# A change to a kernel

A Trainium2 kernel in raw Bass. Each change is traced through the code before it is run; then its result is given, and at the end why.

## The inputs

From the reference program:

~~~python
kernel_name = 'mk_perceiver_d2_seqx_r8_8bb12e'
~~~

The reference program's inputs, by name, type and shape:

~~~text
x: float32 [2, 128, 256]
ctx_512: float32 [2, 2048, 64]
L0_xattn_Wq: float32 [256, 256]
L0_xattn_Wkv_expand: float32 [512, 64]
L0_xattn_Wout: float32 [256, 256]
L0_attn_W_qkvz: float32 [12288, 256]
L0_attn_W_ba: float32 [64, 256]
L0_attn_conv_w: float32 [8192, 4]
L0_attn_dt_bias: float32 [32]
L0_attn_A_log: float32 [32]
L0_attn_norm_w: float32 [128]
L0_attn_W_out: float32 [256, 4096]
L0_ffn_w1: float32 [1024, 256]
L0_ffn_w2: float32 [256, 1024]
L1_xattn_Wq: float32 [2048, 256]
L1_xattn_w_kc_q: float32 [16, 128, 192]
L1_xattn_w_kc_kv: float32 [16, 128, 64]
L1_xattn_W_qr: float32 [16, 192, 64]
L1_xattn_W_kr: float32 [16, 64, 64]
L1_xattn_Wo: float32 [256, 2048]
L1_attn_W_kv_down: float32 [256, 64]
L1_attn_W_k_nope: float32 [64, 512]
L1_attn_W_k_rope: float32 [64, 256]
L1_attn_W_v: float32 [64, 512]
L1_attn_W_q_down: float32 [256, 192]
L1_attn_W_q_nope: float32 [192, 2048]
L1_attn_W_q_rope: float32 [192, 1024]
L1_attn_W_o: float32 [2048, 256]
L1_ffn_Wg: float32 [8, 256]
L1_ffn_W1: float32 [896, 256]
L1_ffn_W2: float32 [256, 896]
L1_ffn_W3: float32 [896, 256]
L1_ffn_A1: float32 [8, 32, 256]
L1_ffn_B1: float32 [8, 896, 32]
L1_ffn_A2: float32 [8, 32, 896]
L1_ffn_B2: float32 [8, 256, 32]
L1_ffn_A3: float32 [8, 32, 256]
L1_ffn_B3: float32 [8, 896, 32]
~~~

## The kernel

This version passes the check below. Parts that the changes do not touch are left out, as marked.

~~~python
from contextlib import ExitStack
import concourse.bass as bass
from concourse import mybir
F32 = mybir.dt.float32
BF16 = mybir.dt.bfloat16
U32 = mybir.dt.uint32
ALU = mybir.AluOpType
ACT = mybir.ActivationFunctionType
AX = mybir.AxisListType.X
P = 128
B = 2
D = 256
DC = D // P
TOK = B * P
CTX = 2048
LAT = 64
# ... lines 17 to 25 left out
X_H, X_K, X_CQ, X_R = 16, 128, 192, 64
XQ = X_CQ // 2
KT = CTX // P
# ... lines 29 to 47 left out
        self.eng, self.sem, self.n, self.at, self.per = eng, sem, 0, None, 0
# ... lines 49 to 52 left out
    def enter(self, i, first, per):
        self.at, self.per, self.start = i, per, self.n
        self.n -= first * per
        self.shift = first * per
    def leave(self, turns):
        used = self.n + self.shift - self.start
        assert used == self.per, used
        self.n, self.at = self.start + self.per * turns, None
def build(nc, a, upto=6):
    ctx = ExitStack()
    def sem(name):
        return ctx.enter_context(nc.semaphore(name))
    def sb(name, shape, dt=F32):
        return ctx.enter_context(nc.sbuf_tensor(name, shape, dt))
    with ctx:
        bk = [ctx.enter_context(nc.psum_tensor(f"bank{i}", [P, 512], F32))[:] for i in range(4)]
        scores = ctx.enter_context(nc.psum_tensor("scores", [P, 4, 512], F32))
        bk += [scores[:, i, :] for i in range(4)]
        X = sb("X", [P, B, D])
        cst = sb("cst", [P, C_ALL])
        xn = sb("xn", [P, B, D])
        xnT = sb("xnT", [P, DC, TOK])
# ... lines 75 to 80 left out
        ident = cst[:, C_ID:C_ID + P]
        env = dict(locals())
        s = dict(
            x_in=sem("x_in"), cst_in=sem("cst_in"), ones_set=sem("ones_set"),
            ln_var=sem("ln_var"), ln_rstd=sem("ln_rstd"), ln_xn=sem("ln_xn"),
# ... lines 86 to 100 left out
            nc.vector.tensor_scalar(veps[:], mv[:, :, 1], 1e-5, None, ALU.add).then_inc(s["ln_var"], 1)
# ... lines 102 to 107 left out
            nc.gpsimd.tensor_tensor(rstd[:], veps[:], mhalf[:, 0:B], ALU.pow).then_inc(s["ln_rstd"], 1)
# ... lines 109 to 118 left out
        env.update(ln_vector=ln_vector, ln_gpsimd=ln_gpsimd, ln_tensor=ln_tensor, ln_scalar=ln_scalar, turned=turned)
        kept, bc = ctx.enter_context(ExitStack()), ctx.enter_context(ExitStack())
        def sb_kept(name, shape, dt=F32):
            return kept.enter_context(nc.sbuf_tensor(name, shape, dt))
        def sb_bc(name, shape, dt=F32):
            return bc.enter_context(nc.sbuf_tensor(name, shape, dt))
        env["w_d"] = early_d(a, sb_kept, sb_bc, sem, nc, env["pool_link"])
# ... lines 126 to 140 left out
            def _(sp):
                sp.dma_start(X[:], a["x"].rearrange("b t d -> t b d")).then_inc(s["x_in"], 16)
                sp.dma_start(cst[:, 0:C_LV], a["cst"][:, 0:C_LV]).then_inc(s["cst_in"], 16)
                sp.wait_ge(s["x_in"], 16)
                sp.wait_ge(s["cst_in"], 16)
            @block.vector
            def _(dve):
                dve.memset(ones[:], 1.0)
                dve.memset(mhalf[:], -0.5)
# ... lines 150 to 161 left out
                    def _(dve):
                        for used in env["used"]:
                            dve.sem_clear(used)
        with nc.Block() as block:
            @block.sync
            def _(sp):
                sp.dma_start(a["out"].rearrange("b t d -> t b d"), X[:]).then_inc(s["out_done"], 16)
                sp.wait_ge(s["out_done"], 16)
def stage_a(nc, a, env, own):
    X, xnT, bk, ident, cst, s = (env[k] for k in ("X", "xnT", "bk", "ident", "cst", "s"))
    link = env["dve_link"]
    def sb(name, shape, dt=F32):
        return own.enter_context(nc.sbuf_tensor("a_" + name, shape, dt))
    def sem(name):
        env["used"].append(own.enter_context(nc.semaphore("a_" + name)))
        return env["used"][-1]
# ... lines 178 to 180 left out
    wkv = sb("wkv", [LAT, 2 * D])
    wo = sb("wo", [P, DC, D])
# ... lines 183 to 187 left out
    S = sb("S", [P, B, 4, 4, P])
    nmax = sb("nmax", [P, B, 4, 4])
    sums = sb("sums", [P, B, 4, 4])
    rec = sb("rec", [P, B, 4, 4])
    PT = sb("PT", [P, B, 4, 4, P])
# ... lines 193 to 195 left out
    sc_mm, sc_masked, nmax_done, exp_done, tr_mm, tr_cp = (sem(n) for n in "sc_mm sc_masked nmax_done exp_done tr_mm tr_cp".split())
    rec_done, pv_mm, o_cp, ot_mm, ot_cp, y_mm = (sem(n) for n in "rec_done pv_mm o_cp ot_mm ot_cp y_mm".split())
    with nc.Block() as block:
        @block.sync
        def _(sp):
            for t, d in ((ctxT, "a_ctxT"), (wq, "a_wq"), (wkv, "a_wkv"), (wo, "a_wo")):
                sp.dma_start(t[:], a[d]).then_inc(loads, 16)
            env["prefetch"](sp, "a")
        @block.gpsimd
        def _(pool):
            pool.memset(wq_pad[:], 0.0).then_inc(padded, 1)
            pool.memset(wk_pad[:], 0.0).then_inc(padded, 1)
            env["ln_gpsimd"](0)
            pool.wait_ge(padded, 2)
            pool.wait_ge(loads, 64)
            pool.tensor_copy(wk_pad[:, :, 0:A_HD], wkv[:, 0:D].rearrange("p (h e) -> p h e", h=A_H)).then_inc(padded, 1)
            for c in range(DC):
                pool.tensor_copy(wq_pad[:, c, :, 0:A_HD],
                                 wq[:, c, :].rearrange("p (h e) -> p h e", h=A_H)).then_inc(padded, 1)
# ... lines 215 to 317 left out
        wo=[sb(f"b_wo{x}", [P, RATIO, D]) for x in range(2)], wba=sb("b_wba", [P, DC, 2 * G_V]),
        dtb=sb("b_dtb", [P, G_V]), alog=sb("b_alog", [P, G_V]), normw=sb("b_normw", [P, 1]),
        w_in=sem("b_w_in"), small_in=sem("b_small_in"), slab_in=[sem(f"b_slab_in{x}") for x in range(2)],
# ... lines 321 to 332 left out
def stage_b(nc, a, env, own):
    X, xnT, bk, ident, cst, s, mhalf, ones = (env[k] for k in ("X", "xnT", "bk", "ident", "cst", "s", "mhalf", "ones"))
    vlink, plink, alink = env["dve_link"], env["pool_link"], env["act_link"]
# ... lines 336 to 340 left out
    def sb(name, shape, dt=F32):
        return own.enter_context(nc.sbuf_tensor("b_" + name, shape, dt))
    def two(name, shape):
        return [sb(f"{name}{x}", shape) for x in range(2)]
    def sem(name):
        env["used"].append(own.enter_context(nc.semaphore("b_" + name)))
        return env["used"][-1]
    w = env["w_b"]
    slab, wz, wo, wba, dtb, alog, normw = w["slab"], w["wz"], w["wo"], w["wba"], w["dtb"], w["alog"], w["normw"]
    w_in, small_in, slab_in, wz_in, wo_in = w["w_in"], w["small_in"], w["slab_in"], w["wz_in"], w["wo_in"]
# ... lines 351 to 364 left out
    r2, vi = sb("r2", [P, 2, B]), sb("vi", [P, 2, B])
# ... lines 366 to 388 left out
    with nc.Block() as block:
# ... lines 390 to 437 left out
            def body(i, more):
                if more:
                    for x in range(2):
                        pool.wait_ge(y_mm, 12 * i + 2 * LAST - 1 + x)
                        pool.tensor_tensor(T[x][:], I4[:], I4[:], ALU.mult).then_inc(t_reset, 1)
                    norm(i + 1)
                else:
                    env["w_d"]["rotate_latents"]()
                for x in range(2):
                    pool.wait_ge(h_var, 2 * i + x + 1)
                    pool.tensor_tensor(hr[x][:], hv[x][:], mhalf[:, 0:4], ALU.pow).then_inc(h_pow, 1)
# ... lines 449 to 466 left out
            def project(i, x, chunks=range(4)):
                if 0 in chunks:
                    pe.wait_ge(slab_in[x], 16 * i + 16)
                    if x or not isinstance(i, int) or i > 0:
                        pe.wait_ge(pads_cp, 2 * i + x)
                for ch in chunks:
                    for c in range(DC):
                        last = pe.matmul(PJ[ch // 2][:, ch % 2 * TOK:(ch % 2 + 1) * TOK],
                                         slab[x][:, (c * 4 + ch) * P:(c * 4 + ch + 1) * P], xnT[:, c, :],
                                         start=(c == 0), stop=(c == DC - 1))
                if 3 in chunks:
                    last.then_inc(proj_mm, 1)
# ... lines 479 to 738 left out
        def _(dve):
# ... lines 740 to 795 left out
            def keys(i):
# ... lines 797 to 828 left out
            def body(i, more):
# ... lines 830 to 884 left out
def stage_c(nc, a, env, own):
    X, bk, cst, s, xn, mhalf, ones = (env[k] for k in ("X", "bk", "cst", "s", "xn", "mhalf", "ones"))
    link, alink, plink = env["dve_link"], env["act_link"], env["pool_link"]
    FC = C_IN // P
    def sb(name, shape, dt=F32):
        return own.enter_context(nc.sbuf_tensor("c_" + name, shape, dt))
    def sem(name):
        env["used"].append(own.enter_context(nc.semaphore("c_" + name)))
        return env["used"][-1]
    w, w_in = env["w_c"]["w"], env["w_c"]["w_in"]
# ... lines 895 to 903 left out
    xq_done, tr_mm, tr_cp, h_mm, h_done, f_done, y_mm, idb = (sem(n) for n in "xq_done tr_mm tr_cp h_mm h_done f_done y_mm idb".split())
    TOT = [bk[1][:, 0:1], bk[7][:, 0:1]]
    with nc.Block() as block:
        @block.gpsimd
        def _(pool):
            env["ln_gpsimd"](2)
            pool.wait_ge(ss_done, 1)
            pool.tensor_tensor(rn[:, 0, :], ssg[:, 0, :], mhalf[:, 0:B], ALU.pow).then_inc(rn_done, 1)
            for b in range(B):
                pool.wait_ge(ss_done, b + 2)
                pool.tensor_tensor(rn[:, 1, b:b + 1], ssg[:, 1, b:b + 1], mhalf[:, 0:1], ALU.pow).then_inc(rn_done, 1)
        @block.scalar
        def _(act):
# ... lines 917 to 936 left out
        def _(pe):
# ... lines 938 to 956 left out
            for n in range(2):
# ... lines 958 to 961 left out
                last.then_inc(tr_mm, 1)
# ... lines 963 to 968 left out
            last.then_inc(y_mm, 1)
        @block.vector
        def _(dve):
            dve.tensor_copy(identb[:], cst[:, C_ID:C_ID + P]).then_inc(idb, 1)
            env["ln_vector"](2)
            def quantise(k, src, n, first, end, turn):
# ... lines 975 to 977 left out
                dve.wait_ge(rn_done, turn)
                for b in range(first, end):
                    link(dve.tensor_scalar(xs[:, b, 0:n], src[:, b, :], rn[:, k, b:b + 1], float(n) ** 0.5, ALU.mult, ALU.mult))
                link(dve.tensor_reduce(am[:, k, bs], xs[:, bs, 0:n], AX, ALU.max, apply_absolute_value=True))
                link(dve.tensor_scalar(am[:, k, bs], am[:, k, bs], 1e-5, None, ALU.max))
                link(dve.reciprocal(sc[:, k, bs], am[:, k, bs]))
                link(dve.tensor_scalar(sc[:, k, bs], sc[:, k, bs], 127.0, None, ALU.mult))
                for b in range(first, end):
                    link(dve.tensor_scalar(xr[:, b, 0:n], xs[:, b, 0:n], sc[:, k, b:b + 1], ROUND, ALU.mult, ALU.add))
                    link(dve.tensor_scalar(xr[:, b, 0:n], xr[:, b, 0:n], -ROUND, 127.0, ALU.add, ALU.min))
                    dve.tensor_scalar(xq[:, b, 0:n], xr[:, b, 0:n], -128.0, None, ALU.max).then_inc(xq_done, 1)
            def product_scale(k):
                dve.tensor_scalar(f[:, k, :], am[:, k, :], wmean[:, k:k + 1], 1.0 / 127.0, ALU.mult, ALU.mult).then_inc(f_done, 1)
            def quantise_weights(k):
                dve.wait_ge(tot_mm, k + 1)
                link(dve.tensor_scalar(wmean[:, k:k + 1], TOT[k], 1.0 / (C_IN * D), 1e-5, ALU.mult, ALU.max))
                link(dve.reciprocal(wscale[:, k:k + 1], wmean[:, k:k + 1]))
                link(dve.tensor_scalar(wr[k][:], w[k][:], wscale[:, k:k + 1], ROUND, ALU.mult, ALU.add))
                link(dve.tensor_scalar(wr[k][:], wr[k][:], -ROUND, 1.0, ALU.add, ALU.min))
                dve.tensor_scalar(wq[k][:], wr[k][:], -1.0, None, ALU.max).then_inc(wq_done, 1)
            quantise_weights(0)
            quantise(0, xn, D, 0, B, 1)
            product_scale(0)
            quantise_weights(1)
            for b in range(B):
                quantise(1, H, C_IN, b, b + 1, b + 2)
            product_scale(1)
            dve.wait_ge(f_done, 2)
            dve.wait_ge(y_mm, 1)
            for b in range(B):
# ... lines 1008 to 1358 stand in the diff
        wkvd=sb("e_wkvd", [P, DC, LAT]), wqd=sb("e_wqd", [P, DC, E_QR]),
        wkn=sb("e_wkn", [LAT, E_KV * E_NOPE]), wv=sb("e_wv", [LAT, E_KV * E_V]),
        wkr=sb("e_wkr", [LAT, E_KV, 2, 2, E_ROPE]),
        wqn=sb("e_wqn", [QH, 2, E_H * E_NOPE]),
        wqr=sb("e_wqr", [QH, 2, 2, E_H, E_ROPE]),
        wo=sb("e_wo", [P, E_H, D]), w_in=sem("e_w_in"), loads=5 + 2 * 3 + 2 * 3 + 1)
    def load(sp):
        for t, d in ((w["wkvd"], "e_wkvd"), (w["wqd"], "e_wqd"), (w["wkn"], "e_wkn"), (w["wv"], "e_wv"), (w["wqn"], "e_wqn")):
            sp.dma_start(t[:], a[d]).then_inc(w["w_in"], 16)
        kr = a["e_wkr"].rearrange("l (n e) -> l n e", n=E_KV)
        for twice in range(2):
            sp.dma_start(w["wkr"][:, :, 0, twice, :], kr).then_inc(w["w_in"], 16)
            for half in range(2):
                sp.dma_start(w["wkr"][:, :, 1, twice, half * RH:(half + 1) * RH], kr[:, :, (1 - half) * RH:(2 - half) * RH]).then_inc(w["w_in"], 16)
        for c in range(2):
            qr = a["e_wqr"][:, c, :].rearrange("p (h e) -> p h e", h=E_H)
            sp.dma_start(w["wqr"][:, c, 0], qr).then_inc(w["w_in"], 16)
            for half in range(2):
                sp.dma_start(w["wqr"][:, c, 1, :, half * RH:(half + 1) * RH], qr[:, :, (1 - half) * RH:(2 - half) * RH]).then_inc(w["w_in"], 16)
        sp.dma_start(w["wo"][:], a["e_wo"]).then_inc(w["w_in"], 16)
    w["load"] = load
    return w
def stage_e(nc, a, env, own):
    X, xnT, bk, ident, cst, s = (env[k] for k in ("X", "xnT", "bk", "ident", "cst", "s"))
    link = env["dve_link"]
    QH, RH = E_QR // 2, E_ROPE // 2
    NP = E_REP // 2
    def sb(name, shape, dt=F32):
        return own.enter_context(nc.sbuf_tensor("e_" + name, shape, dt))
    def two(name, shape):
        return [sb(f"{name}{x}", shape) for x in range(2)]
    def sem(name):
        env["used"].append(own.enter_context(nc.semaphore("e_" + name)))
        return env["used"][-1]
    w = env["w_e"]
    wkvd, wqd, wkn, wv, wkr, wqn, wqr, wo, w_in = w["wkvd"], w["wqd"], w["wkn"], w["wv"], w["wkr"], w["wqn"], w["wqr"], w["wo"], w["w_in"]
# ... lines 1395 to 1399 left out
    r1, r2 = sb("r1", [P, TOK]), sb("r2", [P, TOK])
    S, PT, oT = (two(n, [P, E_REP, P]) for n in ("S", "PT", "oT"))
    nmax, sums, rec = (two(n, [P, E_REP]) for n in ("nmax", "sums", "rec"))
    (kz, c_mm, c_cp, v_mm, v_cp, kn_mm, kr_mm, qn_mm, qr_mm, kn_cp, kr_cp, qn_cp, qr_cp, sc_mm, masked, nmax_done, exp_done,
     rec_done, norm_done, tr_mm, tr_cp, pv_mm, pv_cp, y_mm, x_acc) = (sem(n) for n in (
# ... lines 1405 to 1407 left out
    scale = (E_NOPE + E_ROPE) ** -0.5
    with nc.Block() as block:
        @block.sync
        def _(sp):
            env["prefetch"](sp, "e")
        @block.gpsimd
        def _(pool):
            env["ln_gpsimd"](4)
            for x in range(2):
                for hh in range(2):
                    pool.memset(krT[hh][x][:], 0.0).then_inc(kz, 1)
        @block.tensor
        def _(pe):
# ... lines 1421 to 1433 left out
            def project(n):
# ... lines 1435 to 1463 left out
            for n in range(E_KV):
# ... lines 1465 to 1470 left out
                for b in range(B):
                    if n:
                        pe.wait_ge(pv_cp, B * (n - 1) + b + 1)
                    tok = slice(b * P, (b + 1) * P)
# ... lines 1475 to 1498 left out
        def _(act):
# ... lines 1500 to 1516 left out
            for n in range(E_KV):
                for b in range(B):
                    act.wait_ge(nmax_done, B * n + b + 1)
                    for j in range(E_REP):
                        last = act.activation(S[b][:, j, :], S[b][:, j, :], ACT.Exp, bias=nmax[b][:, j:j + 1],
                                              accum_out=sums[b][:, j:j + 1])
# ... lines 1523 to 1531 left out
        def _(dve):
# ... lines 1533 to 1596 left out
def stage_f(nc, a, env, own):
    X, xnT, bk, ident, cst, s = (env[k] for k in ("X", "xnT", "bk", "ident", "cst", "s"))
    link = env["dve_link"]
# ... lines 1600 to 1602 left out
    def sb(name, shape, dt=F32):
        return own.enter_context(nc.sbuf_tensor("f_" + name, shape, dt))
    def sem(name):
        env["used"].append(own.enter_context(nc.semaphore("f_" + name)))
        return env["used"][-1]
    w = env["w_f"]
    wg, w1, w3, a1, a3, b1, b3, w2, a2, b2, w_in = w["wg"], w["w1"], w["w3"], w["a1"], w["a3"], w["b1"], w["b3"], w["w2"], w["a2"], w["b2"], w["w_in"]
    nm, sums, rs = sb("nm", [P, B]), sb("sums", [P, B]), sb("rs", [P, B])
# ... lines 1611 to 1621 left out
     rw_done, rw_mm, rw_cp, x2_done, x2s_done, a2_mm, a2_done, ams_done, y_mm) = (sem(n) for n in (
         "lg_mm nm_done ex_done mk_done mt_mm mt_cp a_mm am_done base_mm base_cp x1_mm x3_mm h1_done h3_done g_done gated "
         "rw_done rw_mm rw_cp x2_done x2s_done a2_mm a2_done ams_done y_mm").split())
# ... lines 1625 to 1629 left out
        def _(pool):
            env["ln_gpsimd"](5)
# ... lines 1632 to 1784 left out
    for half in range(2):
# ... lines 1786 to 1859 left out
~~~

## The check

Each version is built for the chip and then run in the instruction-level simulator with its race detector on. The run must end, and the outputs must be finite and agree with the reference within bounds. A version can fail by a data race, a semaphore race, a deadlock, NaN or inf, wrong values, a read of memory that it has not written, or a refusal by the build. The simulator fills memory that was never written with NaN and refuses most reads of bytes that still belong to an earlier tile.

## Change 1, to the kernel above

~~~diff
--- before.py
+++ after.py
@@ -1008,351 +1008,353 @@
                 link(dve.scalar_tensor_tensor(X[:, b, :], bk[6][:, b * D:(b + 1) * D], f[:, 1, b:b + 1], X[:, b, :], ALU.mult, ALU.add))
 def early_d(a, sb, sb_bc, sem, nc, link):
     w = dict(
-        KV=sb("d_KV", [P, KT, B, 2, LAT]), w128=[sb(f"d_w128{x}", [P, DC * X_K + X_CQ]) for x in range(2)],
-        w64=[sb(f"d_w64{x}", [X_R, X_CQ + LAT]) for x in range(2)], raw=sb_bc("d_raw", [P, KT, B, LAT]),
+        KV=sb("d_KV", [P, KT, B * LAT + 2]), w128=[sb(f"d_w128{x}", [P, DC * X_K + X_CQ]) for x in range(4)],
+        w64=[sb(f"d_w64{x}", [X_R, X_CQ + LAT]) for x in range(4)], raw=sb_bc("d_raw", [P, KT, B, LAT]),
         swapped=sb_bc("d_swapped", [P, KT, B, LAT]), rope=sb_bc("d_rope", [P, 2, KT, LAT]),
-        raw_in=sem("d_raw_in"), rope_in=sem("d_rope_in"), kv_done=sem("d_kv_done"), w_in=[sem(f"d_w_in{x}") for x in range(2)])
+        raw_in=sem("d_raw_in"), rope_in=sem("d_rope_in"), kv_one=sem("d_kv_one"), kv_done=sem("d_kv_done"),
+        w_in=[sem(f"d_w_in{x}") for x in range(4)])
     def load(sp):
         sp.dma_start(w["raw"][:], a["d_ctx"]).then_inc(w["raw_in"], 16)
         sp.dma_start(w["rope"][:], a["rope"]).then_inc(w["rope_in"], 16)
-        for x in range(2):
+        for x in range(4):
             sp.dma_start(w["w128"][x][:], a["d_w128"][x]).then_inc(w["w_in"][x], 16)
             sp.dma_start(w["w64"][x][:], a["d_w64"][x]).then_inc(w["w_in"][x], 16)
     def rotate_latents():
         HL = LAT // 2
         cos, sin = (w["rope"][:, k].unsqueeze(2).to_broadcast([P, KT, B, LAT]) for k in range(2))
+        for at in (0, B * LAT + 1):
+            nc.gpsimd.memset(w["KV"][:, :, at:at + 1], 1.0).then_inc(w["kv_one"], 1)
         nc.gpsimd.wait_ge(w["raw_in"], 16)
         nc.gpsimd.wait_ge(w["rope_in"], 16)
         nc.gpsimd.tensor_tensor(w["swapped"][:, :, :, 0:HL], w["raw"][:, :, :, HL:LAT], sin[:, :, :, 0:HL], ALU.mult)
         link(nc.gpsimd.tensor_tensor(w["swapped"][:, :, :, HL:LAT], w["raw"][:, :, :, 0:HL], sin[:, :, :, HL:LAT], ALU.mult))
         link(nc.gpsimd.tensor_tensor(w["raw"][:], w["raw"][:], cos, ALU.mult))
-        twice = [w[name][:].rearrange("p t b d -> p (t b) d").unsqueeze(2).to_broadcast([P, KT * B, 2, LAT]) for name in ("raw", "swapped")]
-        nc.gpsimd.tensor_tensor(w["KV"][:].rearrange("p t b h d -> p (t b) h d"), *twice, ALU.add).then_inc(w["kv_done"], 1)
+        nc.gpsimd.wait_ge(w["kv_one"], 2)
+        nc.gpsimd.tensor_tensor(w["KV"][:, :, 1:1 + B * LAT].rearrange("p t (b d) -> p t b d", b=B), w["raw"][:], w["swapped"][:], ALU.add).then_inc(w["kv_done"], 1)
     w.update(load=load, rotate_latents=rotate_latents)
     return w
 def stage_d(nc, a, env, own):
     X, xnT, bk, ident, cst, s, scores = (env[k] for k in ("X", "xnT", "bk", "ident", "cst", "s", "scores"))
-    link, alink = env["dve_link"], env["act_link"]
-    HP = X_H // 2
-    KG = KT // 4
+    link = env["dve_link"]
+    G = X_H // 2
+    STEPS = G * B * 4
+    AHEAD = 10
+    ROWS = LAT + 1
     def sb(name, shape, dt=F32):
         return own.enter_context(nc.sbuf_tensor("d_" + name, shape, dt))
-    def two(name, shape, dt=F32):
-        return [sb(f"{name}{x}", shape, dt) for x in range(2)]
+    def several(name, n, shape):
+        return [sb(f"{name}{x}", shape) for x in range(n)]
     def sem(name):
         env["used"].append(own.enter_context(nc.semaphore("d_" + name)))
         return env["used"][-1]
     KV, w128, w64, w_in = env["w_d"]["KV"], env["w_d"]["w128"], env["w_d"]["w64"], env["w_d"]["w_in"]
-    KHM = two("KHM", [P, CTX], BF16)
-    KLH = two("KLH", [P, CTX], BF16)
-    kh, km, kr = two("kh", [P, 512], BF16), two("km", [P, 512], BF16), two("kr", [P, 512])
-    qh, wc = sb("qh", [P, TOK]), sb("wc", [XQ, 2, P])
-    r1, r2, qr = sb("r1", [XQ, 2, TOK]), sb("r2", [XQ, 2, TOK]), sb("qr", [XQ, 2, TOK])
-    QHH, QMM, QHL = two("QHH", [P, TOK], BF16), two("QMM", [P, TOK], BF16), two("QHL", [P, TOK], BF16)
-    qres = sb("qres", [P, TOK])
-    Pr = two("Pr", [P, CTX])
-    Pt = [sb(f"Pt{g}", [P, 4, P]) for g in range(KG)]
-    nm2, negm, sums, rc = sb("nm2", [P, B, 2]), sb("negm", [P, B]), sb("sums", [P, B]), sb("rc", [P, B])
+    KM = sb("KM", [P, CTX])
+    KA = several("KA", B, [ROWS, CTX])
+    QA, QM = several("QA", 3, [ROWS, B, TOK]), several("QM", 3, [P, TOK])
+    qh, wc = several("qh", 2, [P, TOK]), several("wc", 2, [XQ, 2, LAT])
+    r1, r2, qr = (several(n, 2, [XQ, 2, TOK]) for n in ("r1", "r2", "qr"))
+    PT = several("PT", 2, [P, 4, TOK])
+    nm, negm = sb("nm", [P, 2, B, 2, 4]), sb("negm", [P, 2, B * 2])
+    rec = sb("rec", [P, B, 2])
     ctxc = sb("ctxc", [P, B, X_H * LAT])
     wkv, wo = sb("wkv", [X_K, X_H, LAT]), sb("wo", [P, X_H, D])
-    ccT, wlo = two("ccT", [P, TOK]), sb("wlo", [P, HP, D])
-    tail_in = sem("tail_in")
-    (kvt_mm, kh_done, kr_done, k_high, km_done, k_done, qh_done, f1_mm, f1_cp, f2_mm, rope_done, f3_mm, q_done, sc_mm, max_done, exp_done, rc_done, tr_mm,
-     tr_act, tr_dve, pv_mm, ev_done) = (sem(n) for n in (
-         "kvt_mm kh_done kr_done k_high km_done k_done qh_done f1_mm f1_cp f2_mm rope_done f3_mm q_done sc_mm max_done exp_done rc_done tr_mm "
-         "tr_act tr_dve pv_mm ev_done").split())
-    KB = [bk[0], bk[1], bk[2]]
-    TP, CT, FB = [bk[0], bk[1]], bk[2], bk[3]
-    def pairs(eng, body):
-        body(0, True, False)
-        with eng.Fori(1, HP - 1) as p:
-            body(p, False, False)
-        body(HP - 1, False, True)
+    ccT, wlo = sb("ccT", [P, G, TOK]), sb("wlo", [P, G, D])
+    (tail_in, ka_in, ones_set, kt_mm, kt_cp, f1_mm, f1_cp, f2_mm, rope_mul, rope_done, f3_mm, q_done, mx_mm, mx_done,
+     negm_done, row_mm, row_cp, st_mm, exp_done, pv_mm, rec_done, ev_done, w_mm, w_cp, ct_mm, ct_cp, y_mm) = (sem(n) for n in (
+         "tail_in ka_in ones_set kt_mm kt_cp f1_mm f1_cp f2_mm rope_mul rope_done f3_mm q_done mx_mm mx_done "
+         "negm_done row_mm row_cp st_mm exp_done pv_mm rec_done ev_done w_mm w_cp ct_mm ct_cp y_mm").split())
+    MX, PV, FB = [bk[0], bk[1]], bk[2], bk[3]
+    KB = [bk[4], bk[5], bk[6], bk[0]]
+    ST = [scores[:, 0:2, :].rearrange("p g k -> p (g k)"), scores[:, 2:4, :].rearrange("p g k -> p (g k)")]
+    Y = [bk[4], bk[5]]
+    def front_bank(h):
+        return PV if h in (1, 3) else FB
+    def front_at(n):
+        g, k = n // 8 + 2, n % 8
+        return (2 * g + k // 3, k % 3) if g < G and k < 6 else None
+    def fold_at(n):
+        return {47 + k: k for k in range(7)}.get(n, 7 if n == 55 else None)
+    def turn_at(n):
+        return n - 56 if 56 <= n < 63 else None
     with nc.Block() as block:
         @block.sync
         def _(sp):
+            sp.wait_ge(kt_cp, 4)
+            for b in range(B):
+                sp.dma_start(KA[b][0:LAT, :], KM[b * LAT:(b + 1) * LAT, :]).then_inc(ka_in, 16)
+            def next_weights(h):
+                sp.wait_ge(f2_mm, h - 3)
+                sp.dma_start(w128[h % 4][:], a["d_w128"][h]).then_inc(w_in[h % 4], 16)
+                sp.dma_start(w64[h % 4][:], a["d_w64"][h]).then_inc(w_in[h % 4], 16)
+            for h in range(4, 8):
+                next_weights(h)
             sp.dma_start(wo[:], a["d_wo"]).then_inc(tail_in, 16)
             sp.dma_start(wkv[:], a["d_wkv"]).then_inc(tail_in, 16)
             env["prefetch"](sp, "d")
-            with sp.Fori(0, HP - 1) as p:
-                for x in range(2):
-                    sp.wait_ge(f2_mm, 2 * p + x + 1)
-                    sp.dma_start(w128[x][:], a["d_w128"][bass.ds(2 * p + 2 + x, 1)].rearrange("h p n -> (h p) n")).then_inc(w_in[x], 16)
-                    sp.dma_start(w64[x][:], a["d_w64"][bass.ds(2 * p + 2 + x, 1)].rearrange("h p n -> (h p) n")).then_inc(w_in[x], 16)
+            for h in range(8, X_H):
+                next_weights(h)
         @block.gpsimd
         def _(pool):
+            for b in range(B):
+                pool.memset(KA[b][LAT:ROWS, :], 1.0).then_inc(ones_set, 1)
             env["ln_gpsimd"](3)
+            for h in range(X_H):
+                x = h % 2
+                pool.wait_ge(rope_mul, h + 1)
+                if h >= 2:
+                    pool.wait_ge(f3_mm, h - 1)
+                pool.tensor_tensor(qr[x][:], r1[x][:], r2[x][:], ALU.add).then_inc(rope_done, 1)
         @block.tensor
         def _(pe):
-            def turn_keys(k):
-                if k >= 3:
-                    pe.wait_ge(kr_done, k - 2)
-                    pe.wait_ge(kh_done, k - 2)
+            pe.wait_ge(env["w_d"]["kv_done"], 1)
+            for k in range(4):
                 for j in range(4):
-                    last = pe.transpose(KB[k % 3][:, j * P:(j + 1) * P],
-                                        KV[:, 4 * (k % 4) + j, k // 4].rearrange("p h d -> p (h d)"), ident)
-                last.then_inc(kvt_mm, 1)
-            pe.wait_ge(env["w_d"]["kv_done"], 1)
-            for k in range(3):
-                turn_keys(k)
+                    last = pe.transpose(KB[k][:, j * P:(j + 1) * P], KV[:, 4 * k + j, 1:1 + B * LAT], ident)
+                last.then_inc(kt_mm, 1)
             env["ln_tensor"](3)
             pe.wait_ge(s["ln_xT"], env["turned"](3))
-            def front1(p, x):
-                h = 2 * p + x
-                pe.wait_ge(w_in[x], 32 * p + 32)
-                pe.wait_ge(q_done, h)
+            def front1(h):
+                x, bank = h % 4, front_bank(h)
+                pe.wait_ge(w_in[x], 32 * (h // 4) + 32)
+                if h >= 4:
+                    pe.wait_ge(q_done, h)
+                elif h >= 2:
+                    pe.wait_ge(q_done, h - 1)
                 for c in range(DC):
-                    pe.matmul(FB[:, 0:TOK], w128[x][:, c * X_K:(c + 1) * X_K], xnT[:, c, :], start=(c == 0), stop=(c == DC - 1))
+                    pe.matmul(bank[:, 0:TOK], w128[x][:, c * X_K:(c + 1) * X_K], xnT[:, c, :], start=(c == 0), stop=(c == DC - 1))
                 for half in range(2):
-                    last = pe.matmul(FB[0:XQ, TOK + half * P:TOK + (half + 1) * P].rearrange("p (b d) -> p b d", b=B),
-                                     w64[x][:, half * XQ:(half + 1) * XQ],
-                                     w64[x][:, X_CQ:].unsqueeze(1).to_broadcast([X_R, B, LAT]), start=True, stop=True)
+                    last = pe.matmul(bank[0:XQ, TOK + half * LAT:TOK + (half + 1) * LAT], w64[x][:, half * XQ:(half + 1) * XQ],
+                                     w64[x][:, X_CQ:], start=True, stop=True)
                 last.then_inc(f1_mm, 1)
-            def front2(p, x):
-                pe.wait_ge(f1_cp, 2 * p + x + 1)
+            def front2(h):
+                x, bank = h % 4, front_bank(h)
+                pe.wait_ge(f1_cp, h + 1)
                 for half in range(2):
-                    last = pe.matmul(FB[0:XQ, half * TOK:(half + 1) * TOK], w128[x][:, DC * X_K + half * XQ:DC * X_K + (half + 1) * XQ],
-                                     qh[:], start=True, stop=True)
+                    last = pe.matmul(bank[0:XQ, half * TOK:(half + 1) * TOK], w128[x][:, DC * X_K + half * XQ:DC * X_K + (half + 1) * XQ],
+                                     qh[h % 2][:], start=True, stop=True)
                 last.then_inc(f2_mm, 1)
-            def front3(p, x):
-                pe.wait_ge(rope_done, 2 * p + x + 1)
+            def front3(h):
+                x, bank = h % 2, front_bank(h)
+                pe.wait_ge(rope_done, h + 1)
                 for half in range(2):
-                    last = pe.matmul(FB[:, 0:TOK], wc[:, half, :], qr[:, half, :], start=(half == 0), stop=(half == 1))
+                    pe.matmul(bank[0:LAT, 0:TOK], wc[x][:, half, :], qr[x][:, half, :], start=(half == 0), stop=(half == 1))
+                for half in range(2):
+                    last = pe.matmul(bank[LAT:P, 0:P], wc[x][:, half, :], qr[x][:, half, P:TOK], start=(half == 0), stop=(half == 1))
                 last.then_inc(f3_mm, 1)
-            def turn(m, b, g):
-                if g >= 2:
-                    pe.wait_ge(tr_act, 2 * m + g - 1)
-                elif not (isinstance(m, int) and m == 0):
-                    pe.wait_ge(tr_dve, 2 * m + g - 1)
+            def front(h, part):
+                (front1, front2, front3)[part](h)
+            def maxima(m):
+                g, hh, c = m // 8, m % 8 // 4, m % 4
+                keys, q = slice(c * 512, (c + 1) * 512), slice(hh * P, (hh + 1) * P)
+                pe.wait_ge(q_done, 2 * g + hh + 1)
+                if m:
+                    pe.wait_ge(mx_done, 2 * m - 1)
+                pe.matmul(MX[0], QA[g % 3][0:LAT, 0, q], KM[0:LAT, keys], start=True, stop=True).then_inc(mx_mm, 1)
+                if m:
+                    pe.wait_ge(mx_done, 2 * m)
+                pe.matmul(MX[1], QM[g % 3][LAT:P, q], KM[LAT:P, keys], start=True, stop=True).then_inc(mx_mm, 1)
+            def rows(g):
+                pe.wait_ge(negm_done, g + 1)
+                pe.wait_ge(q_done, min(2 * g + 4, X_H))
+                if g == G - 1:
+                    pe.wait_ge(w_cp, 7)
+                for k in range(2 * B):
+                    last = pe.matmul(FB[LAT:ROWS, k * P:(k + 1) * P], negm[:, g % 2, k:k + 1], ident, start=True, stop=True)
+                last.then_inc(row_mm, 1)
+            def score(n):
+                g, b, t = n // 8, n // 4 % 2, n % 4
+                if n == 0:
+                    pe.wait_ge(ka_in, 16 * B)
+                    pe.wait_ge(ones_set, B)
+                if n % 8 == 0:
+                    pe.wait_ge(row_cp, g + 1)
+                if n >= 2:
+                    pe.wait_ge(exp_done, n - 1)
                 for j in range(4):
-                    at = (4 * g + j) * P
-                    last = pe.transpose(TP[g % 2][:, j * P:(j + 1) * P], Pr[b][:, at:at + P], ident)
-                last.then_inc(tr_mm, 1)
-            def weigh(m, b):
-                pe.wait_ge(ev_done, m)
-                for g in range(KG):
-                    pe.wait_ge(tr_act if g < 2 else tr_dve, 2 * m + g % 2 + 1)
-                    for j in range(4):
-                        t = 4 * g + j
-                        last = pe.matmul(CT[:, 0:LAT], Pt[g][:, j, :], KV[:, t, b, 0, :], start=(t == 0), stop=(t == KT - 1))
-                last.then_inc(pv_mm, 1)
-            front1(0, 0)
-            turn_keys(3)
-            front2(0, 0)
-            turn_keys(4)
-            front3(0, 0)
-            turn_keys(5)
-            def body(p, first, last_pair):
-                for x in range(2):
-                    for b in range(B):
-                        n = 4 * p + 2 * x + b
-                        nxt = (p, 1) if x == 0 else (p + 1, 0)
-                        more = not (last_pair and x == 1)
-                        pe.wait_ge(q_done, 2 * p + x + 1)
-                        pe.wait_ge(exp_done, n)
-                        before = not (first and x == 0 and b == 0)
-                        if first and x == 0 and b == 1:
-                            pe.wait_ge(kr_done, 2 * KG)
-                        if before:
-                            turn(n - 1, 1 - b, 0)
-                            turn(n - 1, 1 - b, 1)
-                        if first and x == 0:
-                            pe.wait_ge(k_done, KG * (b + 1))
-                        tok = slice(b * P, (b + 1) * P)
-                        for g in range(KG):
-                            keys = slice(g * 512, (g + 1) * 512)
-                            pe.matmul(scores[:, g, :], QHH[x][:, tok], KHM[b][:, keys], start=True, stop=False)
-                            pe.matmul(scores[:, g, :], QMM[x][:, tok], KHM[b][:, keys], start=False, stop=False)
-                            pe.matmul(scores[:, g, :], QHL[x][:, tok], KLH[b][:, keys], start=False, stop=True).then_inc(sc_mm, 1)
-                        if first and x == 0 and b == 0:
-                            turn_keys(6)
-                            turn_keys(7)
-                        if before:
-                            turn(n - 1, 1 - b, 2)
-                            turn(n - 1, 1 - b, 3)
-                        if more and b == 0:
-                            front1(*nxt)
-                        if more and b == 1:
-                            front3(*nxt)
-                        if before:
-                            weigh(n - 1, 1 - b)
-                        if more and b == 0:
-                            front2(*nxt)
-            pairs(pe, body)
-            pe.wait_ge(exp_done, 4 * HP)
-            for g in range(KG):
-                turn(4 * HP - 1, 1, g)
-            weigh(4 * HP - 1, 1)
+                    key = (4 * t + j) * P
+                    last = pe.matmul(ST[n % 2][:, j * TOK:(j + 1) * TOK], KA[b][:, key:key + P], QA[g % 3][:, b, :], start=True, stop=True)
+                last.then_inc(st_mm, 1)
+            def weigh(n):
+                g, b, t = n // 8, n // 4 % 2, n % 4
+                pe.wait_ge(exp_done, n + 1)
+                if t == 0 and n:
+                    pe.wait_ge(ev_done, n // 4)
+                for j in range(4):
+                    for hh in range(2):
+                        last = pe.matmul(PV[:, hh * ROWS:(hh + 1) * ROWS], PT[n % 2][:, j, hh * P:(hh + 1) * P], KV[:, 4 * t + j, b * ROWS:(b + 1) * ROWS],
+                                         start=(t + j + hh == 0), stop=(t == 3 and j == 3), skip_group_check=True)
+                if t == 3:
+                    last.then_inc(pv_mm, 1)
+            def fold(k):
+                if k == 0:
+                    pe.wait_ge(tail_in, 32)
+                    pe.wait_ge(row_cp, G - 1)
+                elif k == 7:
+                    pe.wait_ge(row_cp, G)
+                else:
+                    pe.wait_ge(w_cp, k)
+                for hh in range(2):
+                    last = pe.matmul(FB[hh * LAT:(hh + 1) * LAT, 0:D], wkv[:, 2 * k + hh, :], wo[:, 2 * k + hh, :], start=True, stop=True)
+                last.then_inc(w_mm, 1)
+            def turn(k):
+                pe.wait_ge(ev_done, 2 * k + 2)
+                if k:
+                    pe.wait_ge(ct_cp, k)
+                else:
+                    pe.wait_ge(w_cp, G)
+                for b in range(B):
+                    last = pe.transpose(FB[:, b * P:(b + 1) * P], ctxc[:, b, k * P:(k + 1) * P], ident)
+                last.then_inc(ct_mm, 1)
+            def project(k):
+                for b in range(B):
+                    last = pe.matmul(Y[b][:, 0:D], ccT[:, k, b * P:(b + 1) * P], wlo[:, k, :], start=(k == 0), stop=(k == G - 1))
+                if k == G - 1:
+                    last.then_inc(y_mm, 1)
+            pe.wait_ge(kt_cp, 4)
+            front1(0)
+            front1(1)
+            front2(0)
+            front2(1)
+            front3(0)
+            maxima(0)
+            front3(1)
+            front1(2)
+            maxima(1)
+            front1(3)
+            front2(2)
+            maxima(2)
+            front2(3)
+            maxima(3)
+            front3(2)
+            maxima(4)
+            front3(3)
+            for m in range(5, 8):
+                maxima(m)
+            maxima(8)
+            rows(0)
+            maxima(9)
+            score(0)
+            for n in range(STEPS):
+                if n + AHEAD < 8 * G:
+                    maxima(n + AHEAD)
+                if front_at(n):
+                    front(*front_at(n))
+                if fold_at(n) is not None:
+                    fold(fold_at(n))
+                if n % 8 == 6 and n // 8 + 1 < G:
+                    rows(n // 8 + 1)
+                if turn_at(n) is not None:
+                    turn(turn_at(n))
+                if n + 1 < STEPS:
+                    score(n + 1)
+                weigh(n)
+            pe.wait_ge(ct_cp, G - 1)
+            for k in range(4):
+                project(k)
+            turn(G - 1)
+            for k in range(4, G - 1):
+                project(k)
+            pe.wait_ge(ct_cp, G)
+            project(G - 1)
         @block.scalar
         def _(act):
-            def split_keys(k):
-                b, keys, bank = k // 4, slice(k % 4 * 512, (k % 4 + 1) * 512), KB[k % 3]
-                act.wait_ge(kvt_mm, k + 1)
-                if k >= 2:
-                    act.wait_ge(kr_done, k - 1)
-                act.copy(kh[k % 2][:], bank).then_inc(kh_done, 1)
-                act.wait_ge(kh_done, k + 1)
-                act.copy(KHM[b][0:LAT, keys], kh[k % 2][0:LAT, :])
-                act.copy(KLH[b][LAT:P, keys], kh[k % 2][LAT:P, :]).then_inc(k_high, 1)
-            split_keys(0)
-            split_keys(1)
-            split_keys(2)
             env["ln_scalar"](3)
-            def front1(p, x):
-                act.wait_ge(f1_mm, 2 * p + x + 1)
-                act.copy(qh[:], FB[:, 0:TOK])
-                act.copy(wc[:].rearrange("p f d -> p (f d)"), FB[0:XQ, TOK:2 * TOK]).then_inc(f1_cp, 1)
-            def front3(p, x):
-                act.wait_ge(f3_mm, 2 * p + x + 1)
-                act.copy(QHL[x][0:LAT, :], FB[0:LAT, 0:TOK])
-                act.copy(QHH[x][:], FB[:, 0:TOK]).then_inc(qh_done, 1)
-            def keep(m, h, b):
-                act.wait_ge(rc_done, m + 1)
-                act.wait_ge(pv_mm, m + 1)
-                at = slice(h * LAT, (h + 1) * LAT) if isinstance(h, int) else bass.ds(h * LAT, LAT)
-                act.activation(ctxc[:, b, at], CT[:, 0:LAT], ACT.Copy, scale=rc[:, b:b + 1]).then_inc(ev_done, 1)
-            def turn(m):
-                for g in range(2):
-                    act.wait_ge(tr_mm, 4 * m + g + 1)
-                    act.copy(Pt[g][:].rearrange("p j q -> p (j q)"), TP[g]).then_inc(tr_act, 1)
-            front1(0, 0)
-            split_keys(3)
-            front3(0, 0)
-            split_keys(4)
-            split_keys(5)
-            def body(p, first, last_pair):
-                for x in range(2):
-                    for b in range(B):
-                        n = 4 * p + 2 * x + b
-                        nxt = (p, 1) if x == 0 else (p + 1, 0)
-                        more = not (last_pair and x == 1)
-                        if not (first and x == 0 and b == 0):
-                            turn(n - 1)
-                        if first and x == 0 and b == 0:
-                            split_keys(6)
-                            split_keys(7)
-                        if more:
-                            (front1 if b == 0 else front3)(*nxt)
-                        act.wait_ge(max_done, n + 1)
-                        act.activation(Pr[b][:], scores[:].rearrange("p g k -> p (g k)"), ACT.Exp, bias=negm[:, b:b + 1],
-                                       accum_out=sums[:, b:b + 1]).then_inc(exp_done, 1)
-                        if not (first and x == 0 and b == 0):
-                            keep(n - 1, 2 * p + x - (b == 0), 1 - b)
-            pairs(act, body)
-            turn(4 * HP - 1)
-            keep(4 * HP - 1, X_H - 1, 1)
+            def front1(h):
+                x, bank = h % 2, front_bank(h)
+                act.wait_ge(f1_mm, h + 1)
+                act.copy(qh[x][:], bank[:, 0:TOK])
+                act.copy(wc[x][:].rearrange("p f d -> p (f d)"), bank[0:XQ, TOK:TOK + 2 * LAT]).then_inc(f1_cp, 1)
+            def front3(h):
+                g, hh, bank = h // 2, h % 2, front_bank(h)
+                q = slice(hh * P, (hh + 1) * P)
+                act.wait_ge(f3_mm, h + 1)
+                act.copy(QA[g % 3][0:LAT, :, q], bank[0:LAT, 0:TOK].rearrange("p (b t) -> p b t", b=B))
+                act.copy(QM[g % 3][LAT:P, q], bank[LAT:P, 0:P]).then_inc(q_done, 1)
+            def rows(g):
+                act.wait_ge(row_mm, g + 1)
+                act.copy(QA[g % 3][LAT:ROWS, :, :].rearrange("p b t -> p (b t)"), FB[LAT:ROWS, :]).then_inc(row_cp, 1)
+            for h in range(2):
+                front1(h)
+            front3(0)
+            front3(1)
+            front1(2)
+            front1(3)
+            front3(2)
+            front3(3)
+            rows(0)
+            for n in range(STEPS):
+                act.wait_ge(st_mm, n + 1)
+                act.activation(PT[n % 2][:].rearrange("p j t -> p (j t)"), ST[n % 2], ACT.Exp).then_inc(exp_done, 1)
+                if front_at(n) and front_at(n)[1] != 1:
+                    h, part = front_at(n)
+                    (front1 if part == 0 else front3)(h)
+                k = fold_at(n)
+                if k is not None:
+                    act.wait_ge(w_mm, k + 1)
+                    act.copy(wlo[:, k, :], FB[:, 0:D]).then_inc(w_cp, 1)
+                if n % 8 == 6 and n // 8 + 1 < G:
+                    rows(n // 8 + 1)
         @block.vector
         def _(dve):
+            for k in range(4):
+                dve.wait_ge(kt_mm, k + 1)
+                dve.tensor_copy(KM[:, k * 512:(k + 1) * 512], KB[k]).then_inc(kt_cp, 1)
             env["ln_vector"](3)
-            def split_keys(k):
-                b, keys, kx = k // 4, slice(k % 4 * 512, (k % 4 + 1) * 512), k % 2
-                dve.wait_ge(kh_done, k + 1)
-                dve.tensor_tensor(kr[kx][:], KB[k % 3], kh[kx][:], ALU.subtract).then_inc(kr_done, 1)
-                dve.wait_ge(kr_done, k + 1)
-                dve.tensor_copy(KHM[b][LAT:P, keys], kr[kx][LAT:P, :])
-                dve.tensor_copy(km[kx][0:LAT, :], kr[kx][0:LAT, :]).then_inc(km_done, 1)
-                dve.wait_ge(km_done, k + 1)
-                dve.wait_ge(k_high, k + 1)
-                dve.tensor_tensor(KLH[b][0:LAT, keys], kr[kx][0:LAT, :], km[kx][0:LAT, :], ALU.subtract).then_inc(k_done, 1)
-            def split_queries(p, x):
-                dve.wait_ge(qh_done, 2 * p + x + 1)
-                link(dve.tensor_tensor(qres[:], FB[:, 0:TOK], QHH[x][:], ALU.subtract))
-                link(dve.tensor_copy(QMM[x][:], qres[:]))
-                dve.tensor_tensor(QHL[x][LAT:P, :], qres[LAT:P, :], QMM[x][LAT:P, :], ALU.subtract).then_inc(q_done, 1)
-            for k in range(4):
-                split_keys(k)
-            def rotate(p, x):
-                dve.wait_ge(f2_mm, 2 * p + x + 1)
-                q = FB[0:XQ].rearrange("p (f t) -> p f t", f=2)
+            def rotate(h):
+                x, bank = h % 2, front_bank(h)
+                q = bank[0:XQ].rearrange("p (f t) -> p f t", f=2)
                 cq = cst[0:XQ, C_CQ:C_CQ + 2 * TOK].rearrange("p (f t) -> p f t", f=2)
                 sq = cst[0:XQ, C_SQ:C_SQ + 2 * TOK].rearrange("p (f t) -> p f t", f=2)
-                dve.tensor_tensor(r1[:], q, cq, ALU.mult)
+                dve.wait_ge(f2_mm, h + 1)
+                if h >= 2:
+                    dve.wait_ge(rope_done, h - 1)
+                dve.tensor_tensor(r1[x][:], q, cq, ALU.mult)
                 for half in range(2):
-                    last = dve.tensor_tensor(r2[:, half, :], q[:, 1 - half, :], sq[:, half, :], ALU.mult)
-                link(last)
-                dve.tensor_tensor(qr[:], r1[:], r2[:], ALU.add).then_inc(rope_done, 1)
-            def turn(m):
-                for g in range(2, KG):
-                    dve.wait_ge(tr_mm, 4 * m + g + 1)
-                    dve.tensor_copy(Pt[g][:].rearrange("p j q -> p (j q)"), TP[g % 2]).then_inc(tr_dve, 1)
-            rotate(0, 0)
-            split_keys(4)
-            split_queries(0, 0)
-            split_keys(5)
-            def body(p, first, last_pair):
-                for x in range(2):
-                    for b in range(B):
-                        n = 4 * p + 2 * x + b
-                        nxt = (p, 1) if x == 0 else (p + 1, 0)
-                        more = not (last_pair and x == 1)
-                        if b == 1 and more:
-                            rotate(*nxt)
-                        for k in range(2):
-                            dve.wait_ge(sc_mm, 4 * n + 2 * k + 2)
-                            last = dve.tensor_reduce(nm2[:, b, k:k + 1], scores[:, 2 * k:2 * k + 2, :].rearrange("p g k -> p (g k)"),
-                                                     AX, ALU.max, negate=True)
-                        link(last)
-                        dve.tensor_tensor(negm[:, b:b + 1], nm2[:, b, 0:1], nm2[:, b, 1:2], ALU.min).then_inc(max_done, 1)
-                        if not (first and x == 0 and b == 0):
-                            dve.wait_ge(exp_done, n)
-                            dve.reciprocal(rc[:, 1 - b:2 - b], sums[:, 1 - b:2 - b]).then_inc(rc_done, 1)
-                            turn(n - 1)
-                        if first and x == 0 and b == 0:
-                            split_keys(6)
-                            split_keys(7)
-                        if b == 1 and more:
-                            split_queries(*nxt)
-            body(0, True, False)
-            per = 10
-            with dve.Fori(1, HP - 1) as p:
-                link.enter(p, 1, per)
-                body(p, False, False)
-                link.leave(HP - 2)
-            body(HP - 1, False, True)
-            dve.wait_ge(exp_done, 4 * HP)
-            dve.reciprocal(rc[:, 1:2], sums[:, 1:2]).then_inc(rc_done, 1)
-            turn(4 * HP - 1)
-    ct_mm, ct_cp, w_mm, w_cp, y_mm = (sem(n) for n in "ct_mm ct_cp w_mm w_cp y_mm".split())
-    with nc.Block() as block:
-        @block.tensor
-        def _(pe):
-            pe.wait_ge(tail_in, 32)
-            for q in range(HP + 1):
-                if q < HP:
-                    if q >= 2:
-                        pe.wait_ge(ct_cp, q - 1)
-                    for b in range(B):
-                        last = pe.transpose(bk[q % 2][:, b * P:(b + 1) * P], ctxc[:, b, q * P:(q + 1) * P], ident)
-                    last.then_inc(ct_mm, 1)
-                    if q >= 2:
-                        pe.wait_ge(w_cp, q - 1)
-                    for hh in range(2):
-                        last = pe.matmul(bk[2 + q % 2][hh * LAT:(hh + 1) * LAT, 0:D], wkv[:, 2 * q + hh, :], wo[:, 2 * q + hh, :],
-                                         start=True, stop=True)
-                    last.then_inc(w_mm, 1)
-                if q >= 1:
-                    k = q - 1
-                    pe.wait_ge(ct_cp, k + 1)
-                    pe.wait_ge(w_cp, k + 1)
-                    for b in range(B):
-                        last = pe.matmul(bk[4 + b][:, 0:D], ccT[k % 2][:, b * P:(b + 1) * P], wlo[:, k, :],
-                                         start=(k == 0), stop=(k == HP - 1))
-                    last.then_inc(y_mm, 1)
-        @block.scalar
-        def _(act):
-            for k in range(HP):
-                act.wait_ge(w_mm, k + 1)
-                act.copy(wlo[:, k, :], bk[2 + k % 2][:, 0:D]).then_inc(w_cp, 1)
-        @block.vector
-        def _(dve):
-            for k in range(HP):
+                    last = dve.tensor_tensor(r2[x][:, half, :], q[:, 1 - half, :], sq[:, half, :], ALU.mult)
+                last.then_inc(rope_mul, 1)
+            def maxima(m):
+                g, hh, c = m // 8, m % 8 // 4, m % 4
+                for b in range(B):
+                    dve.wait_ge(mx_mm, 2 * m + b + 1)
+                    dve.tensor_reduce(nm[:, g % 2, b, hh, c:c + 1], MX[b], AX, ALU.max, negate=True).then_inc(mx_done, 1)
+                if m % 8 == 7:
+                    dve.wait_ge(mx_done, 2 * m + 2)
+                    dve.tensor_reduce(negm[:, g % 2, :], nm[:, g % 2].rearrange("p b h c -> p (b h) c"), AX, ALU.min).then_inc(negm_done, 1)
+            def evacuate(q):
+                g, b = q // 2, q % 2
+                pv = PV[:, 0:2 * ROWS].rearrange("p (h e) -> p h e", h=2)
+                dve.wait_ge(pv_mm, q + 1)
+                one, first = (0, 1) if b == 0 else (LAT, 0)
+                dve.reciprocal(rec[:, b, :], pv[:, :, one]).then_inc(rec_done, 1)
+                dve.wait_ge(rec_done, q + 1)
+                dve.tensor_tensor(ctxc[:, b, g * P:(g + 1) * P].rearrange("p (h e) -> p h e", h=2), pv[:, :, first:first + LAT],
+                                  rec[:, b, :].unsqueeze(2).to_broadcast([P, 2, LAT]), ALU.mult).then_inc(ev_done, 1)
+            def turn(k):
                 dve.wait_ge(ct_mm, k + 1)
-                if k >= 2:
-                    dve.wait_ge(y_mm, k - 1)
-                dve.tensor_copy(ccT[k % 2][:], bk[k % 2][:, 0:TOK]).then_inc(ct_cp, 1)
-            dve.wait_ge(y_mm, HP)
-            for b in range(B):
-                link(dve.tensor_tensor(X[:, b, :], X[:, b, :], bk[4 + b][:, 0:D], ALU.add))
+                dve.tensor_copy(ccT[:, k, :], FB[:, 0:TOK]).then_inc(ct_cp, 1)
+            rotate(0)
+            rotate(1)
+            maxima(0)
+            maxima(1)
+            rotate(2)
+            maxima(2)
+            rotate(3)
+            for m in range(3, AHEAD):
+                maxima(m)
+            for n in range(STEPS):
+                if n and n % 4 == 0:
+                    evacuate(n // 4 - 1)
+                if n + AHEAD < 8 * G:
+                    maxima(n + AHEAD)
+                if front_at(n) and front_at(n)[1] == 1:
+                    rotate(front_at(n)[0])
+                if turn_at(n) is not None:
+                    turn(turn_at(n))
+            evacuate(2 * G - 1)
+            turn(G - 1)
+            dve.wait_ge(y_mm, 1)
+            for b in range(B):
+                link(dve.tensor_tensor(X[:, b, :], X[:, b, :], Y[b][:, 0:D], ALU.add))
 def early_e(a, sb, sem):
     QH, RH = E_QR // 2, E_ROPE // 2
     w = dict(
~~~

### Trace

1. The diff, hunk by hunk.
- `early_d`: `KV` becomes `[P, KT, B*LAT+2]` = [128, 16, 130]; four weight slots, four `w_in`; new `kv_one`.
- `rotate_latents`: two memsets of `KV` columns 0 and 129; the add writes columns 1:129.
- `stage_d` buffers: fp32 `KM`, `KA` [65, 2048], `QA`, `QM`, `PT`; banks MX = bk0/1, PV = bk2, FB = bk3, ST = bk4-5 and bk6-7, KB = bk4, 5, 6, 0, Y = bk4, 5.
- sync: `KM` to `KA` copies, weight reloads. gpsimd: ones row, rope add.
- tensor, scalar, vector: unrolled 64 steps; the tail block and its waits are merged in.

2. `KV`. The memsets and the add touch disjoint columns, and `wait_ge(w["kv_one"], 2)` puts them under `kv_done`. Batch 0 reads 0:65 (one first), batch 1 reads 65:130 (one last), matching `one, first = (0, 1) if b == 0 else (LAT, 0)`.

3. `KM` and `KA`. `kt_cp` reaches 4 after the four copies. Both the `KA` DMAs and PE (`pe.wait_ge(kt_cp, 4)`) wait for it, which also frees bk0 for `maxima(0)` and bk4-6 for `score`. `score(0)` waits `ka_in` 32, the full count of both DMAs, and `ones_set` 2.

4. Weight slots. `next_weights(4)` waits `f2_mm` ≥ 1; `front2(0)` is the last reader of slot 0, and the Trainium skill ("TensorE: Matmul & The Clock Gate") states matmuls end in program order, so `front1(0)`'s reads are over too. Head 15: `f2_mm` ≥ 12 is `front2(11)`, slot 3. `front1(15)` waits 32·3+32 = 128, four loads of 32. No later load on a slot is issued before its wait passed.

5. Front banks. Does a front overwrite an unread bank? `front1(2)` (FB) waits `q_done` 1 = copy of head 0; `front1(3)` (PV) waits 2 = head 1; `front1(4)` waits 4. `front2` waits `f1_cp`; `front3` waits `rope_done`, which follows `rope_mul`, the last DVE read of the bank. `front3`'s two groups sit in partitions 0:64 and 64:128, different quadrants. `weigh(0)` writes PV after `rows(0)` waited `q_done` ≥ 4, the copy out of PV for head 3.

6. FB between `rows` and the next user. `rows(0)` writes FB row 64, ACT reads it and raises `row_cp` to 1. `score(0)` waits `row_cp` 1 and precedes `front1(4)` at n=0. In the loop `rows(g+1)` runs at n=8g+6, and at n=8g+7 `score(8g+8)` waits `row_cp` g+2 before the front at n=8g+8. `rows(g)` waits `q_done` min(2g+4, 16): at n=6, g=1 needs 6 = `front3(5)`, issued at n=5; ACT copies it at its n=5 after `st_mm` 6, which PE issued at n=4. No cycle.

7. Folds and turns in FB. Fronts end at n=45 (head 15). `rows(6)` at n=46 waits `q_done` 16. `fold(0)` at n=47 waits `row_cp` 7 = `rows(6)`. `fold(1..6)` at n=48..53 wait `w_cp` k. `rows(7)` at n=54 waits `w_cp` 7. `fold(7)` at 55 waits `row_cp` 8. `turn(0)` at 56 waits `w_cp` 8 and `ev_done` 2; `turn(6)` at 62 waits `ev_done` 14, given by `evacuate(13)` at DVE n=56. Every handover has its wait.

8. `QA`/`QM` rotation. `front3(4)` writes slot 2 at n=2; head 6 writes slot 0 at n=10, on ACT after `f3_mm` 7. Slot 0's readers, `score(0..7)` and `maxima(0..7)`, are earlier matmuls on PE, complete in order before that increment. Row 64 of slot g%3 is rewritten after `row_mm`, likewise later than group g−3's scores.

9. `PT` and ST. `score(n)` waits `exp_done` n−1, the exp of n−2 on the same ST half. Exp n overwrites `PT[n%2]`, read by `weigh(n-2)`. PE order is `score(n-1)`, `weigh(n-2)`, then `score(n)`, `weigh(n-1)`; `st_mm` n+1 comes from `score(n)`, after `weigh(n-2)`. `act.wait_ge(st_mm, n + 1)` covers it.

10. `qh`, `wc`, `r1`, `r2`, `qr`. ACT `front1(2)` rewrites `wc[0]`, read by `front3(0)`, which precedes PE `front1(2)`. `front1(3)` follows `front3(1)`. Later heads run in sequence. `qh[x]` has no own increment; `f1_cp` sits on the following copy in ACT's FIFO queue. `r1[x]` is covered by `rope_mul` on the last of three DVE instructions; rewrites wait `rope_done` h−1; `qr` rewrites wait `f3_mm` h−1.

11. Maxima. MX[0] of step m waits `mx_done` 2m−1 (b=0 reduce of m−1), MX[1] waits 2m. The `negm` reduce waits `mx_done` 2m+2. Is the rewrite of `nm[:, g%2]` ordered after that reduce's read? Group 2 writes at m=16; the reduce at m=7 raised `negm_done` 1, `rows(0)` waited on it, and `mx_mm` for m=16 comes later on PE. In general `rows(g)` at n=8g−2 precedes `maxima(8g+16)` at n=8g+6. Is `negm[:, g%2]` rewritten under `rows(g)`? The write at m=8g+23 follows `mx_mm` from n=8g+13, after `rows(g)`. `rows(1)` at n=6 needs `negm_done` 2, from m=15 issued at n=5. `maxima(16)` at n=6 needs `q_done` 5, from n=2; `maxima(20)` at n=10 needs 6. All met.

12. PV accumulation. Only `t + j + hh == 0` starts. The Trainium skill ("PSUM — Partial Sum Buffer") states that one start clears the bank's bits and a second group on disjoint columns then overwrites; columns 0:65 and 65:130 are disjoint. `weigh` at t=0 waits `ev_done` n//4. DVE `evacuate(0)` at n=4 precedes its `maxima(14)`; it needs only `pv_mm` 1 from PE n=3. `rec[:, b]` rewrite follows `pv_mm` q+1, behind `ev_done` q.

13. Values. `negm` index k = 2b+hh; `rows` writes FB columns k·128, and `QA[LAT:ROWS]` flat index b·256+hh·128 agrees. The matmul of `negm[:, k:k+1]` with `ident` puts tokens along the row. `KA` row 64 = 1 adds −max, so exp stays near or below 1. `QM[64:128]` holds batch-1 queries against `KM[64:128]`. Outputs start at partitions 0 or 64; ACT copies keep partition ranges.

14. Tail. `project` writes bk4/5 after `weigh(63)` waited `exp_done` 64. It waits `ct_cp` 7, then 8; `wlo` is covered by `w_cp` 8. `turn(7)` waits `ev_done` 16.

15. Space, stage-own bytes per partition: `KM` 8K, `KA` 16K, `QA` 6K, `QM` 3K, `PT` 8K, rope 12K, `qh`/`wc` 3K, `ctxc` 8K, `wkv` 4K, `wo` 16K, `ccT`/`wlo` 16K, about 100K against about 94K before; `KV` drops about 8K, the weight slots add 5.5K. The other stages' totals and the semaphore totals are left out.

16. Weighing. No unordered access, unmet wait or index error was found. The riskiest new access is the sharing of FB by `rows`, `fold` and `turn`, closed by waits such as `pe.wait_ge(row_cp, G - 1)`, `pe.wait_ge(w_cp, 7)` and `pe.wait_ge(w_cp, G)`. Remaining risk lies in same-engine orders resting on one later increment and in build checks. The forecast is a pass.

Verdict before the run: it passes the check (chance of passing: 77 in 100).

### Result

The version failed with a data race.

~~~text
RaceCondition: Serialization hazard (Pool instruction with Q7 core 0 writing SBUF partitions 64-79 then Pool instruction with Q7 core 4 writing SBUF partitions 64-79): the earlier instruction is Pool instruction #86 and engine Pool is only synchronized with Pool instructions through #84 when the current instruction issues; two Q7 cores both reading, or both writing, the same 16 SBUF partitions at the same time can corrupt data and hang the Pool engine (seen on trn2 hardware). Make the Pool engine wait for the earlier instruction's completion before it issues the current one.
Earlier instruction:
I-3123 :  PL Memset out=[dt.float32@d_KA1_set+131072:[[2048, 1], [1, 2048]]] mode=Const constant=1065353216  update:S[d_ones_set]++1
Current instruction:
I-3125 :  PL TensorTensor wait:S[ln_var]>=4 out=[dt.float32@rstd_set:[[2, 128], [1, 2]]] in=[dt.float32@veps_set:[[2, 128], [1, 2]], dt.float32@mhalf_set:[[8, 128], [1, 2]]] op=AluOpType.pow  update:S[ln_rstd]++1
~~~

## Trying a fix

The message sets Pool #86, the memset of `KA[1][LAT:ROWS, :]`, against the rstd `pow` of `env["ln_gpsimd"](3)`. Q7 cores are counted from an operand's start partition. The memset starts at 64, so core 0 serves partitions 64-79; the `pow` covers 128 partitions from 0, so core 4 serves them. Its only printed wait, `ln_var` at 4, says nothing about the memsets, and Pool is synchronized only through #84, which likely leaves the `KA[0]` memset open too. The added memset loop set this off. A repair can make Pool wait for both increments of `ones_set` before the `pow`. One wait after the loop does so, and also covers the later rope adds. The other printed Pool operands in the change start at partition 0.

~~~diff
--- before.py
+++ after.py
@@ -1098,4 +1098,5 @@
             for b in range(B):
                 pool.memset(KA[b][LAT:ROWS, :], 1.0).then_inc(ones_set, 1)
+            pool.wait_ge(ones_set, B)
             env["ln_gpsimd"](3)
             for h in range(X_H):
~~~

`ones_set` reaches 2 only when both memsets have completed, so core 4 cannot start the `pow` on partitions 64-79 beside core 0. The memsets wait for nothing, so no cycle arises, and no count changes: PE still waits for the same 2. The two memsets use the same core and need no wait between them. The main risk is a second fault later in stage d that this early stop hid; the waits recounted there look complete, so a pass is likelier. Chance of passing: 77 in 100.

The patched version passed the check.

The run confirms that the race between the memsets and the rstd `pow` is gone and that no second fault stood behind it under the check; the patched version was not run on a chip. The patch cures the fault with one completion wait and keeps all of the change. It gives up the overlap of the memsets with the `pow`. No other printed place needs mending.

## Why change 1 failed

The rule comes from the message: two Q7 cores must not both write, or both read, the same 16 partitions at once, even on disjoint bytes. The Trainium skill ("GPSIMD Engine Reference") says Pool instructions are no barrier between cores. In the kernel before the change, `env["ln_gpsimd"](3)` stood alone in that Pool block. The message reports corruption and hangs on trn2 hardware; the chip is not run.

The trace in hindsight. No step checked the Pool instructions of `stage_d` against each other; steps 5 and 10 look only at the rope add's own waits. Step 1 lists "gpsimd: ones row, rope add", and step 3 checks only the consumer: "`score(0)` waits `ka_in` 32 … and `ones_set` 2". The trace treated the ones-row memsets as something that matters only to their readers and never looked at their neighbours on the same engine. The place to raise was the printed pair of lines in the Pool block: an operand starting at partition 64, directly followed by `env["ln_gpsimd"](3)`.

Step 16's "No unordered access … was found" rests on this gap, and it ranked FB sharing as the riskiest access. Step 15's "about 94K before" is false: the old `stage_d` buffers printed in the diff sum to about 98K.

To carry over. When a change puts GpSimd instructions whose operands start at different partitions near each other, check each pair of which the earlier may still be running when the later issues. If different Q7 cores both write, or both read, the same 16 partitions, even in different tensors, look for a wait on Pool between them that shows the earlier one complete.
